# A change to a kernel

A Trainium2 kernel in raw Bass. Each change is traced through the code before it is run; then its result is given, and at the end why.

## The inputs

From the reference program:

~~~python
kernel_name = 'mk_adaln_d1_jaxref_r4_8c4e5a'
~~~

The reference program's inputs, by name, type and shape:

~~~text
L0_attn_x: float32 [8, 1024, 256]
L0_attn_Wq_w: float32 [256, 256]
L0_attn_Wq_b: float32 [256]
L0_attn_Wk_w: float32 [256, 256]
L0_attn_Wk_b: float32 [256]
L0_attn_Wv_w: float32 [256, 256]
L0_attn_Wv_b: float32 [256]
L0_attn_Wo_w: float32 [256, 256]
L0_attn_Wo_b: float32 [256]
L0_ffn_W_fc: float32 [1024, 256]
L0_ffn_W_proj: float32 [256, 1024]
L0_c: float32 [8, 256]
L0_wmod: float32 [256, 1536]
~~~

## The kernel

This version passes the check below. Parts that the changes do not touch are left out, as marked.

~~~python
from contextlib import ExitStack
import concourse.bass as bass
from concourse import mybir
F32 = mybir.dt.float32
BF16 = mybir.dt.bfloat16
ACT = mybir.ActivationFunctionType
ALU = mybir.AluOpType
AX_X = mybir.AxisListType.X
B, S, D, H, DK = 8, 1024, 256, 16, 16
FF = 4 * D
P = 128
NB = S // P
NT = D // P
NF = FF // P
QH = 4
NQ = H // QH
BANK = 512
EPS = 1e-5
MASKED = -1e30
QP = [0, 0, 0, 1, 1, 2]
KP = [0, 1, 2, 0, 1, 0]
# ... lines 22 to 40 stand in the diff
SLOT_OF = {i: 8 * t + off // P for t, tile in enumerate(TILES) for i, off in tile}
RING_HEAD = NTILE + 1
RING_S = QH * RING_HEAD
RING_MAX = QH * NTILE
RING_R = NU * QH // 2
def columns(u):
    out, at = [], 0
    for strip in UNITS[u]:
        out.append((strip, at))
        at += strip[2] - strip[1]
    return out
def ring_order():
    out = []
    for hh in range(QH):
        for t in range(NTILE):
            out.append(("s", hh, t))
            if t == 1 and hh:
# ... lines 58 to 70 stand in the diff
    "ln2_stats": 1, "ln2_aggr": 1, "ln2_log": 1, "ln2_exp": 1, "ln2_newton": 4, "xn2_ready": NB,
# ... lines 72 to 79 stand in the diff
C_ID, C_MQ, C_MT, C_SEL, C_DS, C_U, C_SA, C_OH, C_AB = 0, 128, 256, 384, 416, 672, 736, 864, 1888
C_END = 1890
def constants():
# ... lines 83 to 88 left out
    for hh in range(QH):
        for j in range(NB):
            for part in range(ST_PARTS):
                c[32 * hh + 8 * part + j, C_SEL + NB * hh + j] = -1.0
    for j in range(NB):
        for part in range(ST_PARTS):
# ... lines 95 to 103 left out
def build(nc, x, wqT, wkT, wvT, woT, bq, bk, bv, bo, wfcT, wprojT, cT, wmod, consts, out):
    mod_dram = nc.dram_tensor("mod_scratch", (B, 6 * D), F32).ap()
    part_dram = [nc.dram_tensor(f"{n}_parts", (3, D, S), BF16).ap() for n in "qk"]
    with ExitStack() as ctx:
        def sb(name, shape, dt=F32):
            return ctx.enter_context(nc.sbuf_tensor(name, shape, dt))
        def sem(name):
            return ctx.enter_context(nc.semaphore(name))
        x_res = sb("x_res", [P, NB, D])
        x_in = sb("x_in", [P, NB, D])
        tok = sb("tok", [P, NB, D])
        hT1 = sb("hT1", [P, NT, S])
        hT2 = sb("hT2", [P, NT, S])
        q_st = sb("q_st", [P, 2, QH, S], BF16)
        k_st = sb("k_st", [P, 2, QH, S], BF16)
        v1 = sb("v1", [P, NB, H, VW])
# ... lines 120 to 129 left out
        w_q, w_k, w_v, w_o = (sb(n, [P, NT, D]) for n in ("w_q", "w_k", "w_v", "w_o"))
# ... lines 131 to 137 left out
        r_a = sb("r_a", [P, S])
        r_b = sb("r_b", [P, S])
        r_h = sb("r_h", [P, S], BF16)
        r_p = sb("r_p", [P, S], BF16)
        o_t = r_a
        neg, lin = r_a, r_b
        suf = sb("suf", [P, NQ, NB])
# ... lines 145 to 154 left out
        id_f = sb("id_f", [P, P])
        id_b = sb("id_b", [P, P], BF16)
        mask_q = sb("mask_q", [P, P], BF16)
        mask_t = sb("mask_t", [P, P], BF16)
        sel = sb("sel", [P, QH * NB], BF16)
        d_ones = sb("d_ones", [P, NB, 32])
# ... lines 161 to 166 stand in the diff
        c_e = ef[:, 9 * S:9 * S + NT * B]
        c_s = ef[:, 10 * S:10 * S + NT * B]
        mod_sb = ef[0:B, 12 * S:12 * S + 6 * D]
        mod_t = ef[0:B, 14 * S:14 * S + 2 * D]
        mod_u = ef[0:B, 14 * S + 2 * D:14 * S + 4 * D]
        ring = [ctx.enter_context(nc.psum_tensor(f"ring{i}", [P, 2 * BANK], F32)) for i in range(2)]
# ... lines 173 to 180 stand in the diff
        weights_in, consts_in, ready, mod_step = (
            sem(n) for n in ("weights_in", "consts_in", "ready", "mod_step"))
        s_modmm = sem("mod_product")
        mod_own = sem("mod_own")
        def val(b, name, n):
            return b * PER[name] + n
        def strip_e(u, hh, c, strip):
            at = BANK * u + c
            return e[:, hh, at:at + strip[2] - strip[1]]
        def ring_base(g, last):
            at = g * (RING_S + RING_R)
            return at, at + (0 if last and g == NQ - 1 else RING_S)
        def s_target(g, n):
            late = LATE_S.get(g, 0)
            return max(0, RING_S * (n + 1 - late)) // (QH * NU - late)
        def freed(r, last):
            g, n = divmod(r, RING_S + RING_R)
            if last and g == NQ - 1:
                return "ring_free", (RING_MAX + RING_R) * g + n + 1
            if n < RING_S and RING[n][0] == "m":
                return "turned", QH * g + RING[n][1] + 1
            read = sum(use[0] == "s" for use in RING[:n + 1]) + max(0, n + 1 - RING_S)
            return "ring_free", (RING_MAX + RING_R) * g + read
        first = {"ring_ready": RING_S, "ring_free": RING_MAX, "turned": QH}
        def wait_ring(eng, b, name, n):
            eng.wait_ge(s[name], first[name] + val(b, name, n))
# ... lines 207 to 212 left out
        def _(sp):
# ... lines 214 to 255 left out
            def row(b, last):
# ... lines 257 to 282 left out
                sp.wait_ge(s["pv_ready"], val(b, "pv_ready", NQ))
# ... lines 284 to 296 left out
        def _(pe):
            pe.wait_ge(consts_in, 48)
            pe.wait_ge(mod_step, 3)
            for n in range(3):
                for k in range(NT):
                    mm = pe.matmul(bank1(USE_V + n)[0:B, :], c_s[:, B * k:B * k + B], wmod_sb[:, k, BANK * n:BANK * n + BANK],
                                   start=(k == 0), stop=(k == NT - 1))
            mm.then_inc(s_modmm, 1)
# ... lines 305 to 311 stand in the diff
            def take2(b, use):
                if use >= 4:
                    pe.wait_ge(s["d2_evac"], val(b, "d2_evac", use - 3))
                return bank2(use)
            def turn(take, r, use0, n, done, src, normed):
                half, ft = n // NT, n % NT
                ps = take(r, use0 + n)
                if normed:
                    pe.wait_ge(s[normed], val(r, normed, 4 * half + 4))
                for i in range(4):
                    mm = pe.transpose(ps[:, P * i:P * i + P], src[:, 4 * half + i, P * ft:P * ft + P], id_f[:, :])
                mm.then_inc(s[done], 1)
            def project_qk(r, ot, n):
                t, half = n // 2, n % 2
                ps = take1(r, (USE_QK0, USE_QK1)[ot] + n)
                if ot == 0 and t == 0:
                    pe.wait_ge(s["d1_evac"], val(r, "d1_evac", USE_HT1 + 2 * half + 2))
                for k in range(NT):
                    mm = pe.matmul(ps, (w_q, w_k)[t][:, k, P * ot:P * ot + P], hT1[:, k, BANK * half:BANK * half + BANK],
                                   start=(k == 0), stop=(k == NT - 1))
                mm.then_inc(s["d1_ready"], 1)
            def tokens_by(ps, src, n, w):
                for i in range(2):
                    for k in range(NT):
# ... lines 336 to 351 stand in the diff
                par = g % 2
                slot = ring[r % 2]
                if r >= 2:
                    name, k = freed(r - 2, False)
                    if prologue:
                        pe.wait_ge(s[name], k)
                    else:
                        wait_ring(pe, b, name, k)
                if n == 0:
                    pe.wait_ge(s[f"stack{par}"], val(b, f"stack{par}", 192 * (g // 2 + 1)))
                if kind == "s":
                    for i, off in TILES[t]:
                        q = q_st[0:KROWS, par, hh, P * i:P * i + P]
                        c, end, diag = off, off + P * (i + 1), off + P * i
                        while c < end:
                            stop = min(end, (c // BANK + 1) * BANK)
                            last = c <= diag < stop
                            mm = pe.matmul(slot[:, c:stop], q, k_st[0:KROWS, par, hh, c - off:stop - off],
                                           start=True, stop=not last, skip_group_check=True)
                            if last:
                                mm = pe.matmul(slot[:, diag:diag + P], id_b[:, :], mask_q[:, :],
                                               start=False, stop=True, skip_group_check=True)
                            c = stop
                else:
                    pe.wait_ge(s["max_lo"], val(b, "max_lo", QH * g + hh + 1))
                    view = slot[:, 0:BANK].bitcast(BF16)
                    for i in range(NB):
                        at = SLOT_OF[i]
                        mm = pe.transpose(view[KROWS:KROWS + 16, P * i:P * i + P], maxp[:, hh % 2, at:at + NB, :].rearrange("p w a -> p (w a)"), id_b[:, :])
                mm.then_inc(s["ring_ready"], 1)
            for n in range(4):
# ... lines 383 to 406 stand in the diff
                    pe.wait_ge(s["pv_evac"], val(b, "pv_evac", g + 1))
                    for i in range(NB):
                        mm = pe.transpose(dd[:, P * i:P * i + P], o_t[:, P * i:P * i + P], id_f[:, :])
                    mm.then_inc(s["ot_ready"], 1)
# ... lines 411 to 476 stand in the diff
                            if use < USE_QK0:
# ... lines 478 to 497 stand in the diff
                    turn(take2, b, USE_HT2, n, "d2_ready", tok, "xn2_ready")
                pe.wait_ge(s["ffn_loaded"], val(b, "ffn_loaded", 48))
                for half in range(2):
                    for f in range(NF):
                        ps = take2(b, USE_F1[half] + f)
                        if f == 0:
                            pe.wait_ge(s["d2_evac"], val(b, "d2_evac", USE_HT2 + 2 * half + 2))
                        for k in range(NT):
                            mm = pe.matmul(ps, w_fc[:, k, P * f:P * f + P], hT2[:, k, BANK * half:BANK * half + BANK],
                                           start=(k == 0), stop=(k == NT - 1))
                        mm.then_inc(s["d2_ready"], 1)
                    if half and not last:
# ... lines 510 to 521 stand in the diff
            rows(pe, row)
        @block.scalar
        def _(act):
            act.preload_act_table_set("natural_log_exp_and_others")
            act.wait_ge(consts_in, 48)
            act.activation(c_e, c_T, ACT.Exp, scale=-1.0).then_inc(mod_step, 1)
            act.wait_ge(ready, 1)
            def rstd_guess(r, ln):
                act.wait_ge(s[ln + "_aggr"], val(r, ln + "_aggr", 1))
                act.activation(ln_a[:, :], mv[:, :, 1], ACT.Ln, bias=eps[:, 0:1]).then_inc(s[ln + "_log"], 1)
                act.wait_ge(s[ln + "_log"], val(r, ln + "_log", 1))
                act.activation(rstd[:, :], ln_a[:, :], ACT.Exp, scale=-0.5).then_inc(s[ln + "_exp"], 1)
            def evac1(r, use):
                act.wait_ge(s["d1_ready"], val(r, "d1_ready", use + 1))
                return bank1(use)
            def evac2(b, use):
                act.wait_ge(s["d2_ready"], val(b, "d2_ready", use + 1))
                return bank2(use)
            def modulate(evac, r, use0, n, hT, modc, done):
                half, ft = n // NT, n % NT
                ps = evac(r, use0 + n)
                act.activation(hT[:, ft, BANK * half:BANK * half + BANK], ps, ACT.Identity,
                               bias=modc[:, ft:ft + 1], scale=modc[:, NT + ft:NT + ft + 1]).then_inc(s[done], 1)
            def evac_qk(r, ot, n):
                t, half = n // 2, n % 2
                cols = slice(BANK * half, BANK * half + BANK)
                if half == 0:
                    if t:
                        act.wait_ge(s[f"split{ot}"], val(r, f"split{ot}", 3))
                    elif ot:
                        act.wait_ge(s["split0"], val(r, "split0", 6))
                    if ot and not t:
                        act.wait_ge(s["stored0"], val(r, "stored0", 32))
                    elif not ot and not t and not isinstance(r, int):
                        act.wait_ge(s["stored1"], val(r, "stored1", 0))
# ... lines 557 to 570 stand in the diff
                         ring[n % 2][:, 0:BANK].bitcast(BF16)[KROWS:KROWS + 16, :]).then_inc(s["turned"], 1)
            rstd_guess(0, "ln1")
            act.wait_ge(s["mod1_loaded"], 16)
            for n in range(4):
# ... lines 575 to 604 stand in the diff
                    used = 0
                    for u in range(NU):
                        if g == 0 and u == 7:
                            act.wait_ge(s["out_stored"], val(b, "out_stored", 16))
                        for hh in range(QH):
                            n = QH * (NU * g + u) + hh
                            while r1 > r0 and used < s_target(g, QH * u + hh):
                                if RING[used][0] == "m":
                                    wait_ring(act, b, "ring_ready", r0 + used + 1)
                                    turned(g + 1, used)
                                used += 1
# ... lines 616 to 636 stand in the diff
                                if use == USE_HT1:
                                    act.wait_ge(s["mod1_loaded"], val(b + 1, "mod1_loaded", 16))
                                modulate(evac1, b + 1, USE_HT1, use - USE_HT1, hT1, modc1, "d1_evac")
# ... lines 640 to 660 stand in the diff
                        act.activation(gT(f)[:, BANK * half:BANK * half + BANK], ps, ACT.Relu).then_inc(s["d2_evac"], 1)
                    if not last:
# ... lines 663 to 665 left out
                            rstd_guess(b + 2, "ln1")
# ... lines 667 to 672 stand in the diff
            dve.wait_ge(mod_step, 1)
# ... lines 674 to 677 left out
            dve.tensor_tensor(c_s, c_s, c_T, ALU.mult).then_inc(mod_step, 1)
            dve.wait_ge(consts_in, 48)
            dve.tensor_copy(id_f[:, :], c_sb[:, C_ID:C_ID + P])
            dve.tensor_copy(id_b[:, :], c_sb[:, C_ID:C_ID + P])
            dve.tensor_copy(mask_q[:, :], c_sb[:, C_MQ:C_MQ + P])
            dve.tensor_copy(mask_t[:, :], c_sb[:, C_MT:C_MT + P])
            dve.tensor_copy(sel[:, :], c_sb[:, C_SEL:C_SEL + QH * NB])
            dve.tensor_copy(d_ones[:, :, :], c_sb[:, C_DS:C_DS + 32 * NB].rearrange("p (j c) -> p j c", c=32))
            dve.tensor_copy(u_ind[:, :, :], c_sb[:, C_U:C_U + NB * NB].rearrange("p (j c) -> p j c", c=NB))
            dve.tensor_copy(seed_a[:, :], c_sb[:, C_SA:C_SA + P])
            dve.tensor_copy(seed_b[:, :], c_sb[:, C_OH:C_OH + S])
            dve.tensor_copy(ab[:, :], c_sb[:, C_AB:C_AB + 2])
# ... lines 690 to 695 stand in the diff
            dve.memset(v1[:, :, :, DK + 1:VW], 0.0)
            dve.memset(v1[:, :, :, DK:DK + 1], 1.0)
            dve.wait_ge(s_modmm, 1)
            for n in range(3):
                dve.tensor_copy(mod_sb[:, BANK * n:BANK * n + BANK], bank1(USE_V + n)[0:B, :]).then_inc(mod_own, 1)
# ... lines 701 to 704 left out
            dve.tensor_scalar(gt, g_v[:, :, 2, :], 0.0, 2.0, ALU.is_ge, ALU.mult).then_inc(mod_own, 1)
            dve.scalar_tensor_tensor(out=ga, in0=g_v[:, :, 2, :], scalar=-1.0, in1=g_v[:, :, 2, :],
                                     op0=ALU.mult, op1=ALU.max).then_inc(mod_own, 1)
# ... lines 708 to 711 left out
            dve.scalar_tensor_tensor(out=g_v[:, :, 2, :], in0=gt, scalar=-1.0, in1=ga,
                                     op0=ALU.add, op1=ALU.mult).then_inc(mod_step, 6)
# ... lines 714 to 754 left out
            def maxima(b, g, n, r, prologue=False):
                kind, hh, t = RING[n]
                head = QH * g + hh
                slot = ring[r % 2]
# ... lines 759 to 761 left out
                dve.wait_ge(s["ring_ready"], before["ring_ready"] + val(b, "ring_ready", r + 1))
# ... lines 763 to 768 left out
                if t == NTILE - 1:
                    dve.wait_ge(s["ring_free"], before["ring_free"] + val(b, "ring_free", freed(r, False)[1]))
                    dve.tensor_copy(maxp[:, hh % 2, :, 0], negmax[:, hh % 2, :]).then_inc(s["max_hi"], 1)
# ... lines 772 to 781 left out
            def row(b, last):
                def evac_products(g):
                    dve.wait_ge(s["pv_ready"], val(b, "pv_ready", g + 1))
                    dve.tensor_tensor(o_t[:, :].rearrange("p (i n) -> p i n", n=P), st[:, :].rearrange("p (i n) -> p i n", n=P),
                                      suf[:, g, :].unsqueeze(2).to_broadcast([P, NB, P]), ALU.add).then_inc(s["pv_evac"], 1)
                def divide_outputs(g):
                    dve.wait_ge(s["ot_ready"], val(b, "ot_ready", g + 1))
                    v = dd[:, :].rearrange("p (i h c) -> p i h c", i=NB, c=VW)
                    rc = o_rcp[:, :].rearrange("p (i h) -> p i h", h=QH)
                    dve.reciprocal(rc, v[:, :, :, DK]).then_inc(s["o_rec"], 1)
                    dve.wait_ge(s["o_rec"], val(b, "o_rec", g + 1))
# ... lines 793 to 815 stand in the diff
                for g in range(NQ):
                    r0, r1 = ring_base(g, last)
                    used = 0
                    for u in range(NU):
                        if r1 > r0:
                            while used < s_target(g, QH * u + QH - 1):
                                maxima(b, g + 1, used, r0 + used)
# ... lines 823 to 841 stand in the diff
                            dve.tensor_tensor(v, ring[r % 2][:, :].rearrange("p (i n) -> p i n", i=2), v,
                                              ALU.mult).then_inc(s["ring_free"], 1)
                    evac_products(g)
                divide_outputs(NQ - 1)
                for n in range(4):
                    t2 = tok[:, 2 * n:2 * n + 2, :]
# ... lines 848 to 850 left out
                    dve.tensor_tensor(t2, t2, gates[:, 0:1, :].to_broadcast([P, 2, D]), ALU.mult).then_inc(s["ao"], 1)
# ... lines 852 to 860 left out
                for n in range(4):
                    cols = slice(BANK * (n % 2), BANK * (n % 2) + BANK)
# ... lines 863 to 866 left out
                    for _ in range(4):
                        dve.scalar_tensor_tensor(out=lin[:, cols], in0=mem, scalar=0.9, in1=y,
                                                 op0=ALU.mult, op1=ALU.add).then_inc(s["lif"], 1)
# ... lines 870 to 879 left out
        def _(pool):
# ... lines 881 to 915 left out
                        pool.tensor_tensor(v, v, v, ALU.mult).then_inc(s["sq_done"], 1)
# ... lines 917 to 944 left out
~~~

## The check

Each version is built for the chip and then run in the instruction-level simulator with its race detector on. The run must end, and the outputs must be finite and agree with the reference within bounds. A version can fail by a data race, a semaphore race, a deadlock, NaN or inf, wrong values, a read of memory that it has not written, or a refusal by the build. The simulator fills memory that was never written with NaN and refuses most reads of bytes that still belong to an earlier tile.

## Change 1, to the kernel above

~~~diff
--- before.py
+++ after.py
@@ -22,19 +22,21 @@
 KROWS = DK * len(QP)
 VW = 32
 ST_PARTS = 3
+SPANS = [(0, 512), (512, 768), (768, 1024)]
 UNITS = [
     [(0, 0, 512)],
     [(1, 128, 512), (3, 384, 512)],
-    [(2, 256, 512), (6, 768, 1024)],
-    [(0, 512, 1024)],
-    [(1, 512, 1024)],
-    [(2, 512, 1024)],
-    [(3, 512, 1024)],
-    [(4, 512, 1024)],
-    [(5, 640, 1024), (7, 896, 1024)],
+    [(2, 256, 512), (0, 512, 768)],
+    [(1, 512, 768), (2, 512, 768)],
+    [(3, 512, 768), (4, 512, 768)],
+    [(5, 640, 768), (7, 896, 1024), (0, 768, 1024)],
+    [(1, 768, 1024), (2, 768, 1024)],
+    [(3, 768, 1024), (4, 768, 1024)],
+    [(5, 768, 1024), (6, 768, 1024)],
 ]
 NU = len(UNITS)
-A_UNITS = 3
+SUMMED = {(2, 0): 0, (5, 0): 1, (NU - 1, 1): 2}
+NEEDS = {0: 0, 2: 1, 5: 2}
 TILES = [[(7, 0)], [(6, 0), (0, 896)], [(5, 0), (1, 768)], [(4, 0), (2, 640)], [(3, 0)]]
 NTILE = len(TILES)
 SLOTS = 8 * NTILE
@@ -58,13 +60,19 @@
                 out.append(("m", hh - 1, 0))
     return out + [("m", QH - 1, 0)]
 RING = ring_order()
-USE_HT1, USE_QK0, USE_V, USE_QK1, USE_SUF = 0, 4, 8, 12, 16
-USES1 = 17
+USE_HT1, USE_QK0, USE_V, USE_QK1, USE_SUM, USE_SUF = 0, 4, 8, 12, 16, 17
+USES1 = 18
 USE_AT, USE_O, USE_HT2, USE_F1, USE_F2 = 0, 4, 8, (12, 22), (20, 30)
 USES2 = 32
 LATE_S = {0: 8}
-BETWEEN = [{2: USE_HT1, 3: USE_HT1 + 1, 4: USE_HT1 + 2, 5: USE_HT1 + 3},
-           {2: USE_QK0, 3: USE_QK0 + 1, 7: USE_QK0 + 2, 8: USE_QK0 + 3}]
+BETWEEN = [{1: USE_HT1, 3: USE_HT1 + 1, 5: USE_HT1 + 2, 7: USE_HT1 + 3},
+           {1: USE_QK0, 3: USE_QK0 + 1, 6: USE_QK0 + 2, 8: USE_QK0 + 3}]
+SUMS_AT = {(2, 1): [(0, 0)], (2, 3): [(0, 1), (1, 0)], (3, 1): [(1, 1), (2, 0)], (3, 3): [(2, 1)]}
+for _u in range(4, NU):
+    SUMS_AT[_u, 1], SUMS_AT[_u, 3] = [(_u - 1, 0)], [(_u - 1, 1)]
+SUM_STEPS = {(4, 0): [("log", 0)], (4, 2): [("exp", 0)], (5, 1): [("hi", 0)], (6, 1): [("mid", 0)],
+             (7, 0): [("log", 1)], (7, 1): [("exp", 1)], (8, 0): [("hi", 1)], (8, 2): [("mid", 1)]}
+INVERT = {4: [("a", 0)], 5: [("b", 0)], 6: [("c", 0)], 7: [("a", 1)], 8: [("b", 1), ("c", 1)]}
 PER = {
     "xin_loaded": 16, "mod1_loaded": 16, "xres_loaded": 16, "mod2_loaded": 32, "ffn_loaded": 48,
     "ln1_stats": 1, "ln1_aggr": 1, "ln1_log": 1, "ln1_exp": 1, "ln1_newton": 4, "xn1_ready": NB,
@@ -72,8 +80,8 @@
     "d1_ready": USES1, "d1_evac": USES1, "d2_ready": USES2, "d2_evac": USES2, "split0": 6, "split1": 6,
     "stored0": 32, "stored1": 32, "stack0": 384, "stack1": 384, "ring_ready": NQ * (RING_S + RING_R),
     "ring_free": NQ * (RING_MAX + RING_R), "turned": H, "max_hi": H, "max_lo": H, "st_ready": NQ * NU * QH,
-    "e1_done": NQ * NU * QH, "d_ready": 2 * NQ, "r_log": 2 * NQ, "r_exp": 2 * NQ, "r_newton": 4 * NQ,
-    "r_hi": 2 * NQ, "r_rest": 2 * NQ, "r_mid": 2 * NQ, "rp_ready": 2 * NQ, "e2_done": NQ * RING_R,
+    "e1_done": NQ * NU * QH, "d_ready": 3 * NQ, "r_log": 3 * NQ, "r_exp": 3 * NQ, "r_newton": 6 * NQ,
+    "r_hi": 3 * NQ, "r_rest": 3 * NQ, "r_mid": 3 * NQ, "rp_ready": 3 * NQ, "e2_done": NQ * RING_R,
     "pv_ready": NQ, "pv_evac": NQ, "ot_ready": NQ, "o_rec": NQ, "o_norm": NQ, "v_ready": 1,
     "xres_ready": 3, "ao": 4, "x2_ready": 4, "sq_done": 16, "lif": 52, "fin": 8, "out_stored": 64,
 }
@@ -161,6 +169,7 @@
         u_ind = sb("u_ind", [P, NB, NB])
         seed_a = sb("seed_a", [P, P], BF16)
         seed_b = sb("seed_b", [P, S], BF16)
+        suf_t = tok[:, 0:2, :].rearrange("i a n -> i (a n)").rearrange("i (h c) -> i h c", h=H)
         c_sb = ef[:, 0:C_END]
         wmod_sb = ef[:, 4 * S:4 * S + NT * 6 * D].rearrange("p (k n) -> p k n", k=NT)
         c_T = ef[:, 8 * S:8 * S + NT * B]
@@ -173,8 +182,9 @@
         st = ctx.enter_context(nc.psum_tensor("st", [P, 2 * BANK], F32))
         dd = ctx.enter_context(nc.psum_tensor("dd", [P, 2 * BANK], F32))
         def bank1(i):
-            t = dd if i < USE_V else ring[i % 4 // 2]
-            return t[:, BANK * (i % 2):BANK * (i % 2) + BANK]
+            if i < USE_V:
+                return dd[:, 0:BANK]
+            return ring[i % 4 // 2][:, BANK * (i % 2):BANK * (i % 2) + BANK]
         def bank2(i):
             return [st, dd][i % 4 // 2][:, BANK * (i % 2):BANK * (i % 2) + BANK]
         s = {n: sem(n) for n in PER}
@@ -305,7 +315,7 @@
             pe.wait_ge(weights_in, 128)
             pe.wait_ge(ready, 2)
             def take1(r, use):
-                back = 2 if use < USE_V else 4
+                back = 1 if use < USE_V else 4
                 if use >= back and not USE_V <= use < USE_V + 4:
                     pe.wait_ge(s["d1_evac"], val(r, "d1_evac", use - back + 1))
                 return bank1(use)
@@ -336,16 +346,20 @@
                         mm = pe.matmul(ps[:, D * i:D * i + D], src[:, k, P * (2 * n + i):P * (2 * n + i) + P], w[:, k, :],
                                        start=(k == 0), stop=(k == NT - 1))
                 return mm
-            def project_v(r):
-                for n in range(4):
-                    tokens_by(take1(r, USE_V + n), hT1, n, w_v).then_inc(s["d1_ready"], 1)
+            def project_v(r, n):
+                tokens_by(take1(r, USE_V + n), hT1, n, w_v).then_inc(s["d1_ready"], 1)
             def behind(r):
+                ps = take1(r, USE_SUM)
+                pe.wait_ge(s["v_ready"], val(r, "v_ready", 1))
+                for j in range(1, NB):
+                    mm = pe.matmul(ps[0:NB, 0:H * (DK + 1)], u_ind[:, j, :], v1[:, j, :, 0:DK + 1],
+                                   start=(j == 1), stop=(j == NB - 1))
+                mm.then_inc(s["d1_ready"], 1)
+            def behind_turned(r):
                 ps = take1(r, USE_SUF)
-                pe.wait_ge(s["v_ready"], val(r, "v_ready", 1))
+                pe.wait_ge(s["d1_evac"], val(r, "d1_evac", USE_SUM + 1))
                 for g in range(NQ):
-                    for j in range(1, NB):
-                        mm = pe.matmul(ps[:, NB * g:NB * g + NB], v1[:, j, QH * g:QH * g + QH, :].rearrange("p h c -> p (h c)"),
-                                       u_ind[:, j, :], start=(j == 1), stop=(j == NB - 1))
+                    mm = pe.transpose(ps[:, P * g:P * g + P], suf_t[:, QH * g:QH * g + QH, :].rearrange("i h c -> i (h c)"), id_f[:, :])
                 mm.then_inc(s["d1_ready"], 1)
             def ring_use(b, g, n, r, prologue=False):
                 kind, hh, t = RING[n]
@@ -383,24 +397,43 @@
                 turn(take1, 0, USE_HT1, n, "d1_ready", x_in, "xn1_ready")
             for n in range(4):
                 project_qk(0, 0, n)
-            project_v(0)
+            for n in range(4):
+                project_v(0, n)
             for n in range(4):
                 project_qk(0, 1, n)
             behind(0)
+            behind_turned(0)
             pe.wait_ge(s["d1_evac"], USES1)
             for n in range(RING_S):
                 ring_use(0, 0, n, n, True)
             pe.wait_ge(s["ring_free"], RING_MAX)
             pe.wait_ge(s["turned"], QH)
             def row(b, last):
-                def sums(g, u):
+                def sums(g, u, part):
                     pe.wait_ge(s["e1_done"], val(b, "e1_done", QH * (NU * g + u + 1)))
-                    for strip, c in columns(u):
+                    pieces = columns(u)
+                    if len(pieces) == 1:
+                        (j, qa, qb), _ = pieces[0]
+                        mid = (qb - qa) // 2
+                        pieces = [((j, qa, qa + mid), 0), ((j, qa + mid, qb), mid)]
+                    for strip, c in pieces[1:] if part else pieces[:1]:
                         for hh in range(QH):
                             mm = pe.matmul(dd[32 * hh:32 * hh + 32, strip[1]:strip[2]], d_ones[:, strip[0], :], strip_e(u, hh, c, strip),
                                            start=False, stop=False, skip_group_check=True)
-                    if u in (A_UNITS - 1, NU - 1):
+                    if (u, part) in SUMMED:
                         mm.then_inc(s["d_ready"], 1)
+                def one_over_sums(g, r1, u):
+                    for pair in range(2):
+                        r = r1 + 2 * u + pair
+                        wait_ring(pe, b, *freed(r - 2, last))
+                        if u in NEEDS and pair == 0:
+                            pe.wait_ge(s["rp_ready"], val(b, "rp_ready", len(SPANS) * g + NEEDS[u] + 1))
+                        for i in range(2):
+                            hh = 2 * pair + i
+                            for (j, qa, qb), c in columns(u):
+                                mm = pe.matmul(ring[r % 2][:, BANK * i + c:BANK * i + c + qb - qa], sel[:, NB * hh + j:NB * hh + j + 1].to_broadcast([P, P]), r_p[:, qa:qb],
+                                               start=True, stop=True, skip_group_check=True)
+                        mm.then_inc(s["ring_ready"], 1)
                 def outputs(g):
                     if g < len(BETWEEN) and not last:
                         pe.wait_ge(s["d1_evac"], val(b + 1, "d1_evac", 4 * g + 4))
@@ -411,66 +444,57 @@
                 for g in range(NQ):
                     r0, r1 = ring_base(g, last)
                     used = 0
-                    for u in range(NU + 2):
-                        if u < NU:
-                            for hh in range(QH):
-                                if r1 > r0:
-                                    while used < s_target(g, QH * u + hh):
-                                        ring_use(b, g + 1, used, r0 + used)
-                                        used += 1
-                                n = QH * (NU * g + u) + hh
-                                slot = st[:, BANK * (n % 2):BANK * (n % 2) + BANK]
-                                if n % (NU * QH) < 2:
-                                    if g:
-                                        pe.wait_ge(s["pv_evac"], val(b, "pv_evac", g))
-                                else:
-                                    pe.wait_ge(s["e1_done"], val(b, "e1_done", n - 1))
-                                if u == 0 and g:
-                                    wait_ring(pe, b, "turned", QH * (g - 1) + hh + 1)
-                                for (j, qa, qb), c in columns(u):
-                                    diag = qa == P * j
-                                    mm = pe.matmul(slot[:, c:c + qb - qa], k_st[:, g % 2, hh, P * j:P * j + P], q_st[:, g % 2, hh, qa:qb],
-                                                   start=True, stop=not diag, skip_group_check=True)
-                                    if diag:
-                                        mm = pe.matmul(slot[:, c:c + P], id_b[:, :], mask_t[:, :],
-                                                       start=False, stop=True, skip_group_check=True)
-                                mm.then_inc(s["st_ready"], 1)
-                        if u == 1 and g:
-                            outputs(g - 1)
-                        if u == 2:
-                            if g:
-                                pe.wait_ge(s["o_norm"], val(b, "o_norm", g))
-                            for half in range(2):
-                                pe.matmul(dd[:, BANK * half:BANK * half + BANK], seed_a[:, :], seed_b[:, BANK * half:BANK * half + BANK],
-                                          start=True, stop=False, skip_group_check=True)
-                        if u >= 2:
-                            sums(g, u - 2)
+                    for u in range(NU):
+                        for hh in range(QH):
+                            if r1 > r0:
+                                while used < s_target(g, QH * u + hh):
+                                    ring_use(b, g + 1, used, r0 + used)
+                                    used += 1
+                            n = QH * (NU * g + u) + hh
+                            slot = st[:, BANK * (n % 2):BANK * (n % 2) + BANK]
+                            if n % (NU * QH) < 2:
+                                if g:
+                                    pe.wait_ge(s["pv_evac"], val(b, "pv_evac", g))
+                            else:
+                                pe.wait_ge(s["e1_done"], val(b, "e1_done", n - 1))
+                            if u == 0 and g:
+                                wait_ring(pe, b, "turned", QH * (g - 1) + hh + 1)
+                            for (j, qa, qb), c in columns(u):
+                                diag = qa == P * j
+                                mm = pe.matmul(slot[:, c:c + qb - qa], k_st[:, g % 2, hh, P * j:P * j + P], q_st[:, g % 2, hh, qa:qb],
+                                               start=True, stop=not diag, skip_group_check=True)
+                                if diag:
+                                    mm = pe.matmul(slot[:, c:c + P], id_b[:, :], mask_t[:, :],
+                                                   start=False, stop=True, skip_group_check=True)
+                            mm.then_inc(s["st_ready"], 1)
+                            if u == 1 and hh == QH - 1 and g:
+                                outputs(g - 1)
+                            if u == 2 and hh == 1:
+                                if g:
+                                    pe.wait_ge(s["o_norm"], val(b, "o_norm", g))
+                                for half in range(2):
+                                    pe.matmul(dd[:, BANK * half:BANK * half + BANK], seed_a[:, :], seed_b[:, BANK * half:BANK * half + BANK],
+                                              start=True, stop=False, skip_group_check=True)
+                            for uu, part in SUMS_AT.get((u, hh), ()):
+                                sums(g, uu, part)
+                    one_over_sums(g, r1, 0)
+                    for part in range(2):
+                        sums(g, NU - 1, part)
                     def products(u):
                         pe.wait_ge(s["e2_done"], val(b, "e2_done", RING_R * g + 2 * (u + 1)))
-                        todo = [(u, sc) for sc in columns(u) if not (u == 2 and sc[0][0] == 6)]
-                        if u == 3:
-                            todo.append((2, columns(2)[1]))
-                        for uu, (strip, c) in todo:
+                        if u == 0:
+                            pe.matmul(st[:, BANK:2 * BANK], id_b[:, :], mask_t[:, P - 1:P].to_broadcast([P, BANK]),
+                                      start=True, stop=False, skip_group_check=True)
+                        for strip, c in columns(u):
                             for hh in range(QH):
                                 mm = pe.matmul(st[32 * hh:32 * hh + 32, strip[1]:strip[2]], v1[:, strip[0], QH * g + hh, :],
-                                               strip_e(uu, hh, c, strip),
-                                               start=(strip[0] == 0), stop=False, skip_group_check=True)
+                                               strip_e(u, hh, c, strip), start=(u == 0), stop=False, skip_group_check=True)
                         if u == NU - 1:
                             mm.then_inc(s["pv_ready"], 1)
-                    for u in range(NU + 1):
-                        if u < NU:
-                            for pair in range(2):
-                                r = r1 + 2 * u + pair
-                                wait_ring(pe, b, *freed(r - 2, last))
-                                if u in (0, 2) and pair == 0:
-                                    pe.wait_ge(s["rp_ready"], val(b, "rp_ready", 2 * g + (1 if u == 0 else 2)))
-                                for i in range(2):
-                                    hh = 2 * pair + i
-                                    for (j, qa, qb), c in columns(u):
-                                        mm = pe.matmul(ring[r % 2][:, BANK * i + c:BANK * i + c + qb - qa], sel[:, NB * hh + j:NB * hh + j + 1].to_broadcast([P, P]), r_p[:, qa:qb],
-                                                       start=True, stop=True, skip_group_check=True)
-                                mm.then_inc(s["ring_ready"], 1)
-                        if u == 0:
+                    for u in range(NU + 2):
+                        if 0 < u < NU:
+                            one_over_sums(g, r1, u)
+                        if u == 1:
                             pe.wait_ge(s["e1_done"], val(b, "e1_done", QH * NU * (g + 1)))
                         if g < len(BETWEEN) and not last and u in BETWEEN[g]:
                             use = BETWEEN[g][u]
@@ -478,20 +502,25 @@
                                 turn(take1, b + 1, USE_HT1, use - USE_HT1, "d1_ready", x_in, "xn1_ready")
                             else:
                                 project_qk(b + 1, 0, use - USE_QK0)
-                        if u >= 1:
-                            products(u - 1)
+                        if u >= 2:
+                            products(u - 2)
                 if not last:
                     wait_ring(pe, b, "ring_free", PER["ring_free"])
-                    project_v(b + 1)
+                    project_v(b + 1, 0)
                 outputs(NQ - 1)
+                if not last:
+                    project_v(b + 1, 1)
                 pe.wait_ge(s["o_norm"], val(b, "o_norm", NQ))
                 for n in range(4):
                     turn(take2, b, USE_AT, n, "d2_ready", tok, None)
+                if not last:
+                    project_v(b + 1, 2)
                 for n in range(4):
                     ps = take2(b, USE_O + n)
                     pe.wait_ge(s["d2_evac"], val(b, "d2_evac", USE_AT + (2 if n < 2 else 4)))
                     tokens_by(ps, hT2, n, w_o).then_inc(s["d2_ready"], 1)
                 if not last:
+                    project_v(b + 1, 3)
                     for n in range(4):
                         project_qk(b + 1, 1, n)
                 for n in range(4):
@@ -510,12 +539,15 @@
                         behind(b + 1)
                     for n in range(2 * half, 2 * half + 2):
                         ps = take2(b, USE_F2[half] + n % 2)
-                        pe.wait_ge(s["sq_done"], val(b, "sq_done", NF * (half + 1)))
                         for i in range(2):
                             for f in range(NF):
+                                if n == 2 * half and i == 0:
+                                    pe.wait_ge(s["sq_done"], val(b, "sq_done", NF * half + f + 1))
                                 mm = pe.matmul(ps[:, D * i:D * i + D], gT(f)[:, P * (2 * n + i):P * (2 * n + i) + P],
                                                w_proj[:, f // 4, f % 4, :], start=(f == 0), stop=(f == NF - 1))
                         mm.then_inc(s["d2_ready"], 1)
+                        if n == 2 and not last:
+                            behind_turned(b + 1)
                 if not last:
                     pe.wait_ge(s["d1_evac"], val(b + 1, "d1_evac", USES1))
                     pe.wait_ge(s["d2_evac"], val(b, "d2_evac", USES2))
@@ -557,14 +589,17 @@
                 ps = evac1(r, (USE_QK0, USE_QK1)[ot] + n)
                 act.activation(qk_f[:, cols], ps, ACT.Identity, bias=b_qk[:, t, ot:ot + 1])
                 act.activation(qk_p[:, t, 0, cols], ps, ACT.Identity, bias=b_qk[:, t, ot:ot + 1]).then_inc(s["d1_evac"], 1)
-            def evac_v(r):
-                for n in range(4):
-                    ps = evac1(r, USE_V + n)
-                    act.copy(v1[:, 2 * n:2 * n + 2, :, 0:DK],
-                             ps.rearrange("p (i h d) -> p i h d", i=2, d=DK)).then_inc(s["d1_evac"], 1)
+            def evac_v(r, n):
+                ps = evac1(r, USE_V + n)
+                act.copy(v1[:, 2 * n:2 * n + 2, :, 0:DK],
+                         ps.rearrange("p (i h d) -> p i h d", i=2, d=DK)).then_inc(s["d1_evac"], 1)
             def evac_behind(r):
+                ps = evac1(r, USE_SUM)
+                act.copy(suf_t[0:NB, :, 0:DK + 1],
+                         ps[0:NB, 0:H * (DK + 1)].rearrange("i (h c) -> i h c", h=H)).then_inc(s["d1_evac"], 1)
+            def evac_suf(r):
                 ps = evac1(r, USE_SUF)
-                act.copy(suf[:, :, :], ps[:, 0:NQ * NB].rearrange("p (g i) -> p g i", g=NQ)).then_inc(s["d1_evac"], 1)
+                act.copy(suf[:, :, :], ps.rearrange("p (g i) -> p g i", g=NQ)[:, :, 0:NB]).then_inc(s["d1_evac"], 1)
             def turned(g, n):
                 hh = RING[n][1]
                 act.copy(q_st[KROWS:KROWS + 16, g % 2, hh, :],
@@ -575,30 +610,33 @@
                 modulate(evac1, 0, USE_HT1, n, hT1, modc1, "d1_evac")
             for n in range(4):
                 evac_qk(0, 0, n)
-            evac_v(0)
+            for n in range(4):
+                evac_v(0, n)
             for n in range(4):
                 evac_qk(0, 1, n)
             evac_behind(0)
+            evac_suf(0)
             rstd_guess(1, "ln1")
             for n, use in enumerate(RING):
                 if use[0] == "m":
                     act.wait_ge(s["ring_ready"], n + 1)
                     turned(0, n)
             def row(b, last):
-                def sum_log(g, half):
-                    cols = slice(BANK * half, BANK * half + BANK)
-                    n = 2 * g + half
-                    act.wait_ge(s["d_ready"], val(b, "d_ready", n + 1))
+                def sum_log(g, span):
+                    cols = slice(*SPANS[span])
+                    act.wait_ge(s["d_ready"], val(b, "d_ready", len(SPANS) * g + span + 1))
                     act.activation(r_a[:, cols], dd[:, cols], ACT.Ln).then_inc(s["r_log"], 1)
-                    act.wait_ge(s["r_log"], val(b, "r_log", n + 1))
+                def sum_exp(g, span):
+                    cols = slice(*SPANS[span])
+                    act.wait_ge(s["r_log"], val(b, "r_log", len(SPANS) * g + span + 1))
                     act.activation(r_a[:, cols], r_a[:, cols], ACT.Exp, scale=-1.0).then_inc(s["r_exp"], 1)
-                def sum_hi(g, half):
-                    cols = slice(BANK * half, BANK * half + BANK)
-                    act.wait_ge(s["r_newton"], val(b, "r_newton", 2 * (2 * g + half) + 2))
+                def sum_hi(g, span):
+                    cols = slice(*SPANS[span])
+                    act.wait_ge(s["r_newton"], val(b, "r_newton", 2 * (len(SPANS) * g + span) + 2))
                     act.copy(r_h[:, cols], r_b[:, cols]).then_inc(s["r_hi"], 1)
-                def sum_mid(g, half):
-                    cols = slice(BANK * half, BANK * half + BANK)
-                    act.wait_ge(s["r_rest"], val(b, "r_rest", 2 * g + half + 1))
+                def sum_mid(g, span):
+                    cols = slice(*SPANS[span])
+                    act.wait_ge(s["r_rest"], val(b, "r_rest", len(SPANS) * g + span + 1))
                     act.copy(r_h[:, cols], r_a[:, cols]).then_inc(s["r_mid"], 1)
                 for g in range(NQ):
                     r0, r1 = ring_base(g, last)
@@ -616,21 +654,22 @@
                             act.wait_ge(s["st_ready"], val(b, "st_ready", n + 1))
                             act.activation(e[:, hh, BANK * u:BANK * u + BANK], st[:, BANK * (n % 2):BANK * (n % 2) + BANK],
                                            ACT.Exp, scale=DK ** -0.5).then_inc(s["e1_done"], 1)
-                        if u == 4:
-                            sum_log(g, 0)
-                        if u == 5:
-                            sum_hi(g, 0)
-                        if u == 6:
-                            sum_mid(g, 0)
-                    sum_log(g, 1)
-                    sum_hi(g, 1)
+                            for step, span in SUM_STEPS.get((u, hh), ()):
+                                {"log": sum_log, "exp": sum_exp, "hi": sum_hi, "mid": sum_mid}[step](g, span)
+                    def second(u, pair):
+                        wait_ring(act, b, *freed(r1 + 2 * u + pair, last))
+                        v = e[:, 2 * pair:2 * pair + 2, BANK * u:BANK * u + BANK]
+                        act.activation(v, v, ACT.Exp).then_inc(s["e2_done"], 1)
                     for u in range(NU):
                         for pair in range(2):
-                            if u == 0 and pair == 1:
-                                sum_mid(g, 1)
-                            wait_ring(act, b, *freed(r1 + 2 * u + pair, last))
-                            v = e[:, 2 * pair:2 * pair + 2, BANK * u:BANK * u + BANK]
-                            act.activation(v, v, ACT.Exp).then_inc(s["e2_done"], 1)
+                            if (u, pair) == (1, 0):
+                                sum_log(g, 2)
+                                sum_exp(g, 2)
+                            if (u, pair) == (1, 1):
+                                sum_hi(g, 2)
+                            if (u, pair) == (2, 1):
+                                sum_mid(g, 2)
+                            second(u, pair)
                         if g < len(BETWEEN) and not last and u in BETWEEN[g]:
                             use = BETWEEN[g][u]
                             if use < USE_QK0:
@@ -640,21 +679,29 @@
                             else:
                                 evac_qk(b + 1, 0, use - USE_QK0)
                 if not last:
-                    evac_v(b + 1)
+                    evac_v(b + 1, 0)
+                    evac_v(b + 1, 1)
                 for half in range(2):
                     for ft in range(NT):
                         ps = evac2(b, USE_AT + NT * half + ft)
                         act.copy(hT2[:, ft, BANK * half:BANK * half + BANK], ps).then_inc(s["d2_evac"], 1)
+                if not last:
+                    evac_v(b + 1, 2)
                 for n in range(4):
                     ps = evac2(b, USE_O + n)
                     act.copy(tok[:, 2 * n:2 * n + 2, :], ps.rearrange("p (i d) -> p i d", i=2)).then_inc(s["d2_evac"], 1)
+                if not last:
+                    evac_v(b + 1, 3)
                 rstd_guess(b, "ln2")
                 if not last:
-                    for n in range(4):
+                    for n in range(2):
                         evac_qk(b + 1, 1, n)
                 act.wait_ge(s["mod2_loaded"], val(b, "mod2_loaded", 32))
                 for n in range(4):
                     modulate(evac2, b, USE_HT2, n, hT2, modc2, "d2_evac")
+                if not last:
+                    for n in range(2, 4):
+                        evac_qk(b + 1, 1, n)
                 for half in range(2):
                     for f in range(NF):
                         ps = evac2(b, USE_F1[half] + f)
@@ -667,6 +714,8 @@
                     for n in range(2 * half, 2 * half + 2):
                         ps = evac2(b, USE_F2[half] + n % 2)
                         act.activation(n1[:, n, :], ps, ACT.Copy, scale=-1.0).then_inc(s["d2_evac"], 1)
+                        if n == 2 and not last:
+                            evac_suf(b + 1)
             rows(act, row)
         @block.vector
         def _(dve):
@@ -690,6 +739,7 @@
             dve.memset(eps[:, :], EPS)
             dve.memset(q_st[KROWS:P, :, :, :], 0.0)
             dve.memset(negmax[:, :, :], 0.0)
+            dve.memset(tok[:, 0:2, :], 0.0)
             for par in range(2):
                 for hh in range(QH):
                     dve.tensor_copy(k_st[KROWS:P, par, hh, :], c_sb[KROWS:P, C_OH:C_OH + S])
@@ -793,23 +843,23 @@
                     dve.tensor_tensor(tok[:, :, QH * DK * g:QH * DK * (g + 1)].rearrange("p i (h d) -> p i h d", d=DK),
                                       v[:, :, :, 0:DK], rc.unsqueeze(3).to_broadcast([P, NB, QH, DK]),
                                       ALU.mult).then_inc(s["o_norm"], 1)
-                def invert_a(g, half):
-                    cols = slice(BANK * half, BANK * half + BANK)
-                    n = 2 * g + half
+                def invert_a(g, span):
+                    cols = slice(*SPANS[span])
+                    n = len(SPANS) * g + span
                     dve.wait_ge(s["r_exp"], val(b, "r_exp", n + 1))
                     dve.tensor_tensor(r_b[:, cols], dd[:, cols], r_a[:, cols], ALU.mult).then_inc(s["r_newton"], 1)
                     dve.wait_ge(s["r_newton"], val(b, "r_newton", 2 * n + 1))
                     dve.scalar_tensor_tensor(out=r_b[:, cols], in0=r_b[:, cols], scalar=2.0, in1=r_a[:, cols],
                                              op0=ALU.subtract, op1=ALU.mult).then_inc(s["r_newton"], 1)
-                def invert_b(g, half):
-                    cols = slice(BANK * half, BANK * half + BANK)
-                    n = 2 * g + half
+                def invert_b(g, span):
+                    cols = slice(*SPANS[span])
+                    n = len(SPANS) * g + span
                     dve.wait_ge(s["r_hi"], val(b, "r_hi", n + 1))
                     dve.scalar_tensor_tensor(out=r_a[:, cols], in0=r_h[:, cols], scalar=ab[:, 0:1], in1=r_b[:, cols],
                                              op0=ALU.mult, op1=ALU.add).then_inc(s["r_rest"], 1)
-                def invert_c(g, half):
-                    cols = slice(BANK * half, BANK * half + BANK)
-                    n = 2 * g + half
+                def invert_c(g, span):
+                    cols = slice(*SPANS[span])
+                    n = len(SPANS) * g + span
                     dve.wait_ge(s["r_mid"], val(b, "r_mid", n + 1))
                     dve.scalar_tensor_tensor(out=r_p[:, cols], in0=r_h[:, cols], scalar=ab[:, 1:2], in1=r_a[:, cols],
                                              op0=ALU.mult, op1=ALU.add).then_inc(s["rp_ready"], 1)
@@ -823,19 +873,16 @@
                                 used += 1
                         if u == 1 and g:
                             divide_outputs(g - 1)
-                        if u == 5:
-                            invert_a(g, 0)
-                        if u == 6:
-                            invert_b(g, 0)
-                        if u == 7:
-                            invert_c(g, 0)
-                    invert_a(g, 1)
+                        for step, span in INVERT.get(u, ()):
+                            {"a": invert_a, "b": invert_b, "c": invert_c}[step](g, span)
                     for u in range(NU):
                         for pair in range(2):
-                            if (u, pair) == (0, 1):
-                                invert_b(g, 1)
                             if (u, pair) == (1, 1):
-                                invert_c(g, 1)
+                                invert_a(g, 2)
+                            if (u, pair) == (2, 1):
+                                invert_b(g, 2)
+                            if (u, pair) == (3, 1):
+                                invert_c(g, 2)
                             r = r1 + 2 * u + pair
                             wait_ring(dve, b, "ring_ready", r + 1)
                             v = e[:, 2 * pair:2 * pair + 2, BANK * u:BANK * u + BANK]
~~~

### Trace

1. The diff, in order.
- `UNITS` is re-cut. `SPANS`, `SUMMED` and `NEEDS` replace the two halves: 0-512, 512-768, 768-1024.
- `USE_SUM`=16 and `USE_SUF`=17, so `USES1`=18. `BETWEEN`, `SUMS_AT`, `SUM_STEPS` and `INVERT` set new times; `PER` has three steps per g.
- `suf_t` is a view of `tok[:, 0:2, :]`, with a new memset.
- `bank1` for uses below 8 is only `dd[:, 0:BANK]`, with `back` 1.
- `project_v` and `evac_v` are split per n; `behind` is followed by `behind_turned` and `evac_suf`.
- PE: `sums` has parts, the seed moves to (2,1), `one_over_sums` moves, and `products` seeds the second bank of `st`.
- ACT and DVE get span steps; `evac_qk` of ot 1 is divided around `modulate`; `sq_done` is awaited per f.

2. Do the units cover the triangle? Span 0 needs j=0 (0-512), 1 (128), 2 (256) and 3 (384): units 0, 1 and part 0 of 2. `SUMMED[(2, 0)]` is last. Span 1 needs j=0..4 and 5 from 640: unit 2 part 1, units 3 and 4, then (5,0). Span 2 needs 7, 0, 1..6: ending at (8,1). Widths total 512 in each unit (unit 5: 128+128+256). `NEEDS` waits at u=0, 2 and 5, the first users of each `r_p` span. Coverage closes.

3. Accumulation flags. The `dd` seed, `start=True` on both banks, precedes `sums(0,0)` in the same (2,1) trip. In `st`, unit 0 writes bank 0 with `start=True` per 32-row quadrant. Bank 1 first receives id_b times `mask_t[:, P - 1:P]`; the last query column of a transposed causal mask should be unmasked, hence zero, although the constants are left out. Later strips use `start=False` over set bits. This agrees with the zero-region rule of the Trainium skill's PSUM page. The ACT reads of `st` end before, by `e1_done` at u=1.

4. Can the span steps block each other? ACT (4,0) needs `d_ready` 1, which PE gives at (3,1) after `e1_done` 12. DVE u=4 needs exp from ACT (4,2); ACT (5,1) needs DVE u=4. DVE's maxima at u=4 need PE only as far as (4,3), which waits for ACT's (4,1). Span 1: log (7,0) needs `sums(5,0)` at PE (6,1). ACT (8,2) `mid` needs DVE u=8 `b`, after maxima to target 24; the last use is an "m" turn, and the last "s" use, 22, is issued before st (8,2). No cycle. Span 2: log and exp at ACT (1,0), DVE `a` at (1,1), ACT `hi` (1,1), DVE `b` (2,1), ACT `mid` (2,1), DVE `c` (3,1), PE need at u=5. In each trip DVE inverts before the product that ACT's `second` waits for. Closed.

5. `dd` bank 0 in the second phase: is it still read when `turn` overwrites it? `one_over_sums(g, r1, 0)` waited for `rp_ready` of span 0, which follows DVE's read. The next turn waits for `d1_evac` of the previous one (`back` 1), supplied by ACT after trips 1, 3, 5, 7. `outputs` waits for `d1_evac` 4g+4. Bank 1 still holds span 2, and the new `bank1` avoids it. Closed.

6. `suf_t`: ACT writes rows 0-7, columns 0-16 of each head. The transpose reads all 128 rows of 512 columns. The first time the DVE memset covers the rest; later it is finite row data. `evac_suf` keeps only the first NB columns of each block, so other rows vanish. Pad channels 17-31 reach `suf`, but `divide_outputs` reads only channels 0-16. PE's `HT2` transposes precede `behind`, so ACT overwrites `tok` after they complete; `divide_outputs` comes after PE waited for `USES1`. Closed for the printed accesses.

7. Ring banks: use 16 is `ring[0]` low and waits `d1_evac` 13; use 17 is high and waits 14, then 17. V uses 8-11 follow the full `ring_free`. QK1 use 12 waits for 9. The PE and ACT orders of V, AT and O match pairwise. `sq_done` is awaited as 8*half+f+1; with one square per f this covers each `gT(f)`. The pool and split order is left out, so moving `evac_qk` 2-3 behind `HT2` cannot be fully traced.

8. Is `dd` bank 1 safe while two spans live in it? PSUM bank 1 is columns 512-1023 of `dd`. Span 1 is read by `act.activation(r_a[:, cols], dd[:, cols], ACT.Ln)` at (7,0). PE's later writes to the same bank are span 2. `sums(5,1)` at (6,3) precedes st (7,0), whose `st_ready` ACT awaited: ordered. `sums(6,0)` at (7,1) writes `dd[32 * hh:..., 768:1024]`. It waits for `e1_done` QH*7=28 per row at g=0; st (7,1), n=29, also waits for `n - 1`=28. Both values exist before ACT's exp for (7,0) finishes, so neither wait includes the Ln. `d_ready` orders only PE before ACT.

9. The other direction for that pair: ACT's Ln waits for `d_ready` 2, given at (6,1), and nothing of `sums(6,0)`. Thus a PE write and an ACT read of one bank, all four quadrants, have no order. `sums(6,1)` at (7,3) waits through st n=31 for `e1_done` 30, (7,1)'s exp, which ACT runs after the Ln: that pair is ordered. DVE's `dve.tensor_tensor(r_b[:, cols], dd[:, cols], r_a[:, cols], ALU.mult)` for span 1 waits for `r_exp`, after (7,1). PE's `sums(6,1)` and `sums(7,0)` at (8,1) wait for exp counts only, with no `r_newton`, so they too may overlap it.

10. Was this kept apart before? The old halves were whole banks, so readers of half 0 met only writes to the other bank; the new cut at 768 removes that separation. Columns stay disjoint, so bytes do not overlap. The Trainium skill's PSUM page says that two engines on one bank and quadrant collide even at disjoint columns, so byte disjointness does not close it.

11. Ranking. Dataflow, flags, counts and slots close on the printed lines. The open fault is the unordered use of `dd` bank 1, met first in row 0, g=0 at u=7: PE `sums(6,0)` against ACT's Ln of 512-768, then PE against DVE's multiply. The order is missing on every schedule, while real overlap in time depends on the run; whether the detector tracks banks or bytes decides it. The check's list names a bank conflict as a data race, so the forecast is a data race, with real doubt.

Verdict before the run: it fails with a data race (chance of passing: 45 in 100).

### Result

The version failed with a data race.

~~~text
PsumBankConflict: PSUM bank conflict (core 0): Activation READ(dd) and the earlier PE WRITE(dd) both use PSUM bank 7, partitions 0-31, and nothing orders them: the earlier instruction is PE instruction #399 and engine Activation is only synchronized with PE instructions through #396.
Prior Instruction I-928 :  PE Matmult wait:S[e1_done]>=R[PE_tmp_922] out=[dt.float32@dd_set+768:[[1024, 32], [1, 256]]] in=[dt.float32@e_set+3072:[[18432, 128], [1, 256]], dt.float32@d_ones_set+32:[[256, 128], [1, 32]]] start_tensor_calc=False stop_tensor_calc=False tile_size=(128, 32) tile_position=(0, 0) 
Current Instruction I-6501 : ACT Activation wait:S[d_ready]>=R[Activation_tmp_6498] out=[dt.float32@r_a_set+512:[[1024, 128], [1, 256]]] in=[dt.float32@dd_set+512:[[1024, 128], [1, 256]], 0, 1, 0] func=ActivationFunctionType.Ln  update:S[r_log]++1
~~~

## Trying a fix

Steps 8 and 9 found this fault. PE #399 is a `sums(6, 0)` matmul into `dd_set+768`; Activation, synchronized only through PE #396, reads `dd_set+512` with the span-1 Ln. PE needs DVE's later `r_newton` count, awaited after (7,3)'s ring uses: waiting at (7,1) could deadlock.

~~~diff
--- before.py
+++ after.py
@@ -71,4 +71,5 @@
 for _u in range(4, NU):
     SUMS_AT[_u, 1], SUMS_AT[_u, 3] = [(_u - 1, 0)], [(_u - 1, 1)]
+SUMS_AT[7, 3] = SUMS_AT.pop((7, 1)) + SUMS_AT[7, 3]
 SUM_STEPS = {(4, 0): [("log", 0)], (4, 2): [("exp", 0)], (5, 1): [("hi", 0)], (6, 1): [("mid", 0)],
              (7, 0): [("log", 1)], (7, 1): [("exp", 1)], (8, 0): [("hi", 1)], (8, 2): [("mid", 1)]}
@@ -412,4 +413,6 @@
                 def sums(g, u, part):
                     pe.wait_ge(s["e1_done"], val(b, "e1_done", QH * (NU * g + u + 1)))
+                    if (u, part) == (6, 0):
+                        pe.wait_ge(s["r_newton"], val(b, "r_newton", 2 * (len(SPANS) * g + 1) + 1))
                     pieces = columns(u)
                     if len(pieces) == 1:
~~~

The awaited multiply is the last read of span 1 in `dd` and follows ACT's Ln through `r_exp`, so `sums(6, 0)` and all later sums come after both readers. DVE at u=7 needs ring uses only up to `s_target(g, 31)`, which PE issues before the new wait, and ACT needs only (7,1), so no cycle shows. The count 6g+3 fits two increments per span. Left-out pool and split waits, or another fault hidden behind this one, remain the risk. Chance of passing: 77 in 100.

The patched version passed the check.

The run confirms that the patch closes the reported pair and that no deadlock follows; the patched version was not run on a chip. It does not prove separately the later place of the wait or its need for DVE's multiply. The patch cures the fault. It gives up `sums(6, 0)` at (7, 1), and PE's work after (7, 3) now waits for DVE. Moving only the wait and `sums(6, 0)` on to (8, 1) would not do: `sums(6, 1)` at (7, 3) writes the same bank and would again have no order with DVE's multiply.

## Why change 1 failed

Two engines must be ordered per bank × quadrant, even at disjoint columns. The result applies this rule, and it comes from the Trainium skill's PSUM page. In the passing kernel each span of sums in `dd` filled a whole bank (`BANK * half`), which kept its readers apart from the sums still being added.

That page measured the `PSUM_COLLISION` error and mostly wrong reads when accesses overlap, so a chip can be harmed too; this kernel was not run on one.

The trace in hindsight. The forecast was right. Steps 8 to 10 decided it, and their ordering argument holds. Two statements are wrong. Step 11 says that the check's list names a bank conflict as a data race; the printed list names a data race and no bank conflict, and only the result shows that the one is counted as the other. Step 8's "PSUM bank 1" is the second bank of `dd`, which the message calls PSUM bank 7.

The result settles step 11's doubt: for two engines in PSUM the detector goes by bank and quadrant, even where the bytes do not overlap. Step 9's second hazard, DVE's multiply on `dd` span 1, is not named by the message; in the patched version PE's wait for `r_newton` covers that read as well.

Step 3 rested on left-out constants for the `mask_t` column. Step 7 left the pool and split order open; the patched version's pass shows no fault there under the check.

To carry over. When a change re-cuts an accumulated PSUM region into spans that no longer end on a bank edge, check every read of a finished span against the writes still going to its neighbour in that bank. A wait on the finished span's own writes does not order those.
